# A change to a kernel

A Trainium2 kernel in raw Bass. Each change is traced through the code before it is run; then its result is given, and at the end why.

## The inputs

The reference program's inputs, by name, type and shape:

~~~text
L0_attn_x: float32 [8, 1024, 128]
L0_attn_ln_w: float32 [128]
L0_attn_ln_b: float32 [128]
L0_attn_in_proj_w: float32 [128, 800]
L0_attn_conv_w: float32 [512, 4]
L0_attn_conv_b: float32 [512]
L0_attn_dt_bias: float32 [32]
L0_attn_A_log: float32 [32]
L0_attn_D_skip: float32 [32]
L0_attn_rms_w: float32 [256]
L0_attn_out_proj_w: float32 [256, 128]
L0_attn_mlp_w1: float32 [128, 512]
L0_attn_mlp_b1: float32 [512]
L0_attn_mlp_w2: float32 [512, 128]
L0_attn_mlp_b2: float32 [128]
L0_ffn_Wr: float32 [128, 8]
L0_ffn_br: float32 [8]
L0_ffn_W1: float32 [8, 128, 512]
L0_ffn_b1: float32 [8, 512]
L0_ffn_W2: float32 [8, 512, 128]
L0_ffn_b2: float32 [8, 128]
~~~

## The kernel

This version passes the check below. Parts that the changes do not touch are left out, as marked.

~~~python
from contextlib import ExitStack
import concourse.bass as bass
from concourse import mybir
F32 = mybir.dt.float32
BF16 = mybir.dt.bfloat16
I32 = mybir.dt.int32
U32 = mybir.dt.uint32
ALU = mybir.AluOpType
ACT = mybir.ActivationFunctionType
AX = mybir.AxisListType
P = 128
SEQS, LEN, D = 8, 1024, 128
STEPS = LEN // P
TILES = SEQS * STEPS
TOKENS = SEQS * LEN
HEADS, HD, INNER, STATE = 32, 8, 256, 128
# ... lines 17 to 20 left out
CHUNK = 64
# ... lines 22 to 35 left out
def need(eng, sem, t, back=0):
    value = t + 1 - back
    if not isinstance(value, int) or value > 0:
        eng.wait_ge(sem, value)
carrier = [None]
def need_apart(eng, sem, t, back=0):
    need(eng, sem, t, back)
# ... lines 43 to 60 left out
def build(nc, x, ln_w, ln_b, in_proj_w, conv_w, conv_b, dt_bias, A_log, D_skip, rms_w, out_proj_w,
# ... lines 62 to 65 left out
    with ExitStack() as ctx:
# ... lines 67 to 71 left out
        def sem(name):
            s = nc.alloc_semaphore(name=name)
            stage_sems.append(s)
            return s
# ... lines 76 to 82 left out
        causal = sb("causal", [P, P])
# ... lines 84 to 126 left out
        minus_m, mr = sb("minus_m", [P, TILES]), sb("mean_rstd", [P, TILES])
        with ExitStack() as st:
# ... lines 129 to 134 left out
            QUARTERS = STEPS // 2
            QT = TILES // QUARTERS
            QC = QT * HEADS
            LOADS, FIRST, CONVS = 10, 5, 3
            WARM = 9
            xall = sbt("n_x", [P, TILES, D])
            hn = sbt("n_hn", [P, 2, SEQS, D])
            hc = sbt("n_hc", [P, SEQS - ONACT, D])
            stats = sbt("n_stats", [P, TILES, 6])
            sd2, scale2, sd1, shift2 = (sbt("n_" + n, [P, TILES]) for n in ("sd2", "scale2", "sd1", "shift2"))
            raws = sbt("n_raws", [P, 2, 512])
            eps2 = sbt("n_eps2", [P, 1])
            warm = sbt("n_warm", [P, 1])
            wo = sbt("n_wo", [P, 2, D])
            rmsw = sbt("n_rmsw", [P, 2])
            dtb = sbt("n_dtb", [P, HEADS])
            alog, expa, aneg = (sbt("n_" + n, [P, HEADS]) for n in ("alog", "expa", "aneg"))
            pT = [pst(f"n_pT{k}", [P, 2, 512]) for k in range(2)]
            pR, pX = pst("n_pR", [P, 512]), pst("n_pX", [P, 512])
            pE = [pst(f"n_pE{k}", [P, 512]) for k in range(2)]
            pC = [pE[0][:, :], pE[1][:, :], pT[0][:, 0, :], pT[0][:, 1, :]]
            pG = [[pT[1][:, 0, :], pT[1][:, 1, :], pR[:, :], pX[:, :]], pC]
            s_x = [sem(f"n_x{g}") for g in range(STEPS)]
            (loaded, s_first, s_zrow, s_mask, s_ident, s_ones, s_masks, s_eps, s_stat, s_agg, s_root, s_sc, s_sh, s_hna, s_hc, s_hnp,
             s_turn, s_aff, s_halo, s_raw, s_raws, s_back, s_rawr, s_min, s_exp, s_ln, s_a, s_neg, s_dt, s_da, s_pc, s_post, s_pre,
             s_pg, s_gap, s_fin, s_all, s_fold) = (
                 sem("n_" + n) for n in (
                     "loaded", "first", "zrow", "mask", "ident", "ones", "masks", "eps", "stat", "agg", "root", "sc", "sh", "hna", "hc",
                     "hnp", "turn", "aff", "halo", "raw", "raws", "back", "rawr", "min", "exp", "ln", "a", "neg", "dt", "da", "pc", "post",
                     "pre", "pg", "gap", "fin", "all", "fold"))
            s_convs, s_pu, s_whole, s_shifted = (sem("n_" + n) for n in ("convs", "pu", "whole", "shifted"))
            x_v = x.rearrange("b (s p) d -> s p b d", p=P)
            def first_pair(f):
                return f.rearrange("p (t c) -> p t c", t=2)
            def first_u(m):
                return pE[m // 2][:, 2 * P * (m % 2):2 * P * (m % 2 + 1)]
            block = st.enter_context(nc.Block())
            def group(g):
                return slice(SEQS * g, SEQS * (g + 1))
            def flat(f, q):
                return f[:, QT * q:QT * (q + 1), :].rearrange("p t h -> p (t h)")
            def flat_all(f):
                return f.rearrange("p t h -> p (t h)")
            @block.sync
            def _(sp):
                for g in range(STEPS):
                    sp.dma_start(xall[:, group(g), :], x_v[g]).then_inc(s_x[g], 16)
                for dst, src in ((w_in[:, :], in_proj_w[:, INNER:INNER + CONV]),
                                 (tap_w[:, :, :], conv_w.rearrange("(m p) k -> p m k", p=P)),
                                 (tap_b[:, :], conv_b.rearrange("(m p) -> p m", p=P))):
                    sp.dma_start(dst, src).then_inc(s_convs, 16)
                loads = [(wo[:, :, :], out_proj_w.rearrange("(c p) d -> p c d", p=P)),
                         (rmsw[:, :], rms_w.rearrange("(c p) -> p c", p=P)),
                         (dskip[:, :], D_skip.partition_broadcast(P)),
                         (w_z[:, :], in_proj_w[:, 0:INNER]),
                         (b1_col[:, :], mlp_b1.rearrange("(c p) -> p c", p=P)),
                         (brow[:, :], br.partition_broadcast(P)),
                         (b2row[:, :], mlp_b2.partition_broadcast(P)),
                         (w_m1[:, :], mlp_w1),
                         (w_m2[:, :, :], mlp_w2.rearrange("(c p) d -> p c d", p=P)),
                         (w_r[:, :], Wr)]
                assert len(loads) == LOADS
                for dst, src in loads:
                    sp.dma_start(dst, src).then_inc(loaded, 16)
                zeros = choice.rearrange("(n p r) d -> n p (r d)", p=P, r=8)
                sp.wait_ge(s_zrow, 1)
                for n in range(2 * TOKENS // (8 * P)):
                    sp.dma_start(zeros[n], zrow[:, :]).then_inc(filled, 16)
                sp.wait_ge(loaded, 16 * LOADS)
                need(sp, s_dt, QUARTERS - 1)
                sp.dma_start(decays[0], flat_all(dt)).then_inc(spilled, 16)
# ... lines 206 to 208 left out
            def _(g_):
# ... lines 210 to 216 left out
                g_.memset(causal[:, :], 1.0).then_inc(s_mask, 1)
# ... lines 218 to 237 left out
                def apply(g):
                    t = slice(SEQS * g + ONACT, SEQS * (g + 1))
                    wide = [P, SEQS - ONACT, D]
                    need(g_, s_agg, g)
                    need(g_, s_hnp, g, 1)
                    g_.tensor_tensor(hc[:, :, :], xall[:, t, :], mv[:, t, 0:1].broadcast_to(wide), ALU.subtract).then_inc(s_hc, 1)
                    need(g_, s_sc, g)
                    need(g_, s_hc, g)
                    need(g_, s_turn, g, 2)
                    g_.tensor_tensor(hn[:, g % 2, ONACT:SEQS, :], hc[:, :, :], scale2[:, t].unsqueeze(2).broadcast_to(wide),
                                     ALU.mult).then_inc(s_hnp, 1)
                def halo(g):
                    need(g_, s_aff, g)
                    g_.tensor_copy(xT[:, group(g + 1), 0:HALO], xT[:, group(g), P:XBLK]).then_inc(s_halo, 1)
                for g in range(STEPS):
                    apply(g)
                    if g >= 3:
                        halo(g - 3)
                for c in range(P // CHUNK):
                    part = causal[:, CHUNK * c:CHUNK * (c + 1)]
                    keep(part, CHUNK * c, 1, -1)
                    keep(part, -CHUNK * c, 0, 1)
                halo(STEPS - 3)
                halo(STEPS - 2)
            @block.tensor
            def _(pe):
                def idle(count):
                    for _ in range(count):
                        pe.matmul(pE[1][:, :], ones[:, :], zrow[:, 0:512], start=True, stop=True)
                def turn(g):
                    need(pe, s_hna, g)
                    need(pe, s_hnp, g)
                    need(pe, s_aff, g, 2)
                    for b in range(SEQS):
                        i = pe.transpose(pT[g % 2][:, b // 4, P * (b % 4):P * (b % 4 + 1)], hn[:, g % 2, b, :], ident[:, :])
                    i.then_inc(s_turn, 1)
                def project_first(m):
                    pe.wait_ge(s_convs, 16 * CONVS)
                    need(pe, s_aff, 0)
                    pe.matmul(first_u(m), w_in[:, P * m:P * (m + 1)], xT[:, 0:2, HALO:XBLK], start=True, stop=True).then_inc(s_pu, 1)
                def raw(q):
                    need(pe, s_aff, 2 * q + 1)
                    need(pe, s_raws, q, 1)
                    for c in range(4):
                        t = QT * q + 4 * c
                        i = pe.matmul(pR[HEADS * c:HEADS * (c + 1), :], w_dt[:, :], xT[:, t:t + 4, HALO:XBLK], start=True, stop=True)
                    i.then_inc(s_raw, 1)
                def back(q):
                    need(pe, s_raws, q)
                    need(pe, s_rawr, q, 1)
                    by_tile = pX[:, :].rearrange("p (c j h) -> p j c h", c=4, h=HEADS)
                    for j in range(4):
                        i = pe.transpose(by_tile[:, j], raws[:, q % 2, P * j:P * (j + 1)], ident[:, :])
                    i.then_inc(s_back, 1)
                def sums(q):
                    need(pe, s_da, q)
                    if q < 2:
                        pe.wait_ge(s_shifted, 6 * (q + 1))
                    if q >= 2:
                        need(pe, s_aff, STEPS - 1)
                    pe.matmul(pC[q], centre[:, :], flat(da, q), start=True, stop=True).then_inc(s_pc, 1)
                def gaps(h):
                    c0, c1, c2 = 2 * QC * h, 2 * QC * h + QC, 2 * QC * h + 2 * QC
                    da_all = flat_all(da)
                    def rows_of(r, a0, a1, bank, at, first):
                        r = slice(32 * r, 32 * (r + 1))
                        return pe.matmul(pG[h][bank][:, at:at + a1 - a0], ones[r, :], da_all[r, a0:a1], start=first, stop=not first,
                                         skip_group_check=True)
                    rows_of(0, c0, c1, 0, 0, True)
                    rows_of(1, c0, c1, 1, 0, True)
                    rows_of(2, c1, c2, 2, 0, True)
                    rows_of(3, c1 - QC // 2, c2 - QC // 2, 3, 0, True).then_inc(s_pg, 1)
                    pe.wait_ge(s_pg, 2 * h + 1)
                    rows_of(0, c1, c2, 3, 0, False)
                    rows_of(1, c1, c2, 2, 0, False)
                    rows_of(2, c0, c1, 1, 0, False)
                    if h:
                        i = rows_of(3, c0 - QC // 2, c1 - QC // 2, 0, 0, False)
                    else:
                        i = rows_of(3, 0, QC // 2, 0, QC // 2, False)
                    i.then_inc(s_pg, 1)
                pe.wait_ge(s_ones, 1)
                pe.wait_ge(s_zrow, 1)
                idle(WARM)
                pe.wait_ge(s_first, 16 * FIRST)
                pe.wait_ge(s_ident, 1)
                for g in range(STEPS):
                    if 3 <= g < 7:
                        project_first(g - 3)
                    turn(g)
                    if g >= 2 and g % 2 == 0:
                        raw(g // 2 - 1)
                    if g >= 3 and g % 2:
# ... lines 331 to 343 left out
            def _(a):
# ... lines 345 to 356 left out
                    a.activation(sd2[:, group(g)], mv[:, group(g), 1], ACT.Sqrt, bias=eps2[:, 0:1], scale=1.0 + EPS).then_inc(s_root, 1)
                def apply(g):
                    need(a, s_sh, g)
                    need(a, s_turn, g, 2)
                    for b in range(ONACT):
                        t = SEQS * g + b
                        i = a.activation(hn[:, g % 2, b, :], xall[:, t, :], ACT.Identity, bias=shift2[:, t:t + 1], scale=scale2[:, t:t + 1])
                    i.then_inc(s_hna, 1)
                def affine(g):
                    need(a, s_turn, g)
                    for h in range(2):
                        t = SEQS * g + 4 * h
                        i = a.activation(xT[:, t:t + 4, HALO:XBLK], pT[g % 2][:, h, :].rearrange("p (t c) -> p t c", c=P),
                                         ACT.Identity, bias=lnb[:, 0:1], scale=lnw[:, 0:1])
                    i.then_inc(s_aff, 1)
                def whole_tap(m):
                    need(a, s_pu, m)
                    a.activation(first_pair(cv[:, 0, m, :]), first_pair(first_u(m)), ACT.Identity,
                                 bias=tap_b[:, m:m + 1], scale=tap_w[:, m, TAPS - 1:TAPS]).then_inc(s_whole, 1)
                def kept(q):
                    need(a, s_raw, q)
                    need(a, s_back, q, 2)
                    a.activation(raws[:, q % 2, :], pR[:, :], ACT.Copy).then_inc(s_raws, 1)
                def exp(q):
                    need(a, s_min, q)
                    a.activation(flat(work, q), flat(work, q), ACT.Exp).then_inc(s_exp, 1)
                def ln(q):
                    need(a, s_exp, q)
                    a.activation(flat(work, q), flat(work, q), ACT.Ln, bias=1.0).then_inc(s_ln, 1)
                def powers(q):
                    need(a, s_pc, q)
                    a.activation(flat(pre, q), pC[q], ACT.Exp, scale=-1.0).then_inc(s_pre, 1)
# ... lines 389 to 398 stand in the diff
                        a.wait_ge(s_first, 16 * FIRST)
                    if g >= 2:
                        affine(g - 2)
                    if g >= 4 and g % 2 == 0:
# ... lines 403 to 408 stand in the diff
                exp(0)
                exp(1)
                affine(STEPS - 1)
                exp(2)
                kept(QUARTERS - 1)
                exp(3)
                for q in range(QUARTERS):
                    ln(q)
                for q in range(QUARTERS):
                    powers(q)
                for h in range(2):
                    a.wait_ge(s_pg, 2 * h + 2)
                    for dst, q, bank in ((gapA, 2 * h, 0), (gapB, 2 * h, 1), (gapB, 2 * h + 1, 2), (gapA, 2 * h + 1, 3)):
                        a.activation(flat(dst, q), pG[h][bank], ACT.Exp).then_inc(s_gap, 1)
            @block.vector
            def _(v):
                def statistics(g):
                    v.wait_ge(s_x[g], 16)
                    for b in range(SEQS):
                        i = v.bn_stats(stats[:, SEQS * g + b, :], xall[:, SEQS * g + b, :])
                    i.then_inc(s_stat, 1)
                def moments(g):
                    need(v, s_stat, g)
                    for b in range(SEQS):
                        i = v.bn_aggr(mv[:, SEQS * g + b, :], stats[:, SEQS * g + b, :])
                    i.then_inc(s_agg, 1)
                def invert(g):
                    need(v, s_root, g)
                    v.reciprocal(scale2[:, group(g)], sd2[:, group(g)]).then_inc(s_sc, 1)
                def shift(g):
                    need(v, s_sc, g)
                    need(v, s_agg, g)
                    v.scalar_tensor_tensor(out=shift2[:, group(g)], in0=mv[:, group(g), 0], scalar=-1.0, in1=scale2[:, group(g)],
                                           op0=ALU.mult, op1=ALU.mult).then_inc(s_sh, 1)
                def biased(q):
                    need(v, s_back, q)
                    v.tensor_tensor(dt[:, QT * q:QT * (q + 1), :], pX[:, :].rearrange("p (b h) -> p b h", h=HEADS),
                                    dtb[:, :].unsqueeze(1).broadcast_to([P, QT, HEADS]), ALU.add).then_inc(s_rawr, 1)
                def lesser(q):
                    need(v, s_rawr, q)
                    v.scalar_tensor_tensor(out=flat(work, q), in0=flat(dt, q), scalar=-1.0, in1=flat(dt, q),
                                           op0=ALU.mult, op1=ALU.min).then_inc(s_min, 1)
                def shifted_taps(m0):
                    need(v, s_whole, m0 + 1)
                    k = 3 * m0
                    for tap in range(TAPS - 2, -1, -1):
                        by = TAPS - 1 - tap
                        for m in (m0, m0 + 1):
                            if by > 1:
                                v.wait_ge(s_shifted, k - 1)
                            to = first_pair(cv[:, 0, m, :])[:, :, by:P]
                            v.scalar_tensor_tensor(out=to, in0=first_pair(first_u(m))[:, :, 0:P - by], scalar=tap_w[:, m, tap:tap + 1], in1=to,
                                                   op0=ALU.mult, op1=ALU.add).then_inc(s_shifted, 1)
                            k += 1
                def decay(q):
                    need(v, s_ln, q)
                    v.scalar_tensor_tensor(out=flat(dt, q), in0=flat(dt, q), scalar=0.0, in1=flat(work, q),
                                           op0=ALU.max, op1=ALU.add).then_inc(s_dt, 1)
                    need(v, s_dt, q)
                    v.tensor_tensor(da[:, QT * q:QT * (q + 1), :], dt[:, QT * q:QT * (q + 1), :],
                                    aneg[:, :].unsqueeze(1).broadcast_to([P, QT, HEADS]), ALU.mult).then_inc(s_da, 1)
                def weighted(q):
                    need(v, s_pre, q)
                    v.tensor_tensor(flat(pre, q), flat(pre, q), flat(dt, q), ALU.mult).then_inc(s_fin, 1)
                for g in range(STEPS):
                    statistics(g)
                    if g >= 1:
                        invert(g - 1)
                    moments(g)
                    if g >= 1:
                        shift(g - 1)
                    if g == 6:
                        v.wait_ge(s_first, 16 * FIRST)
                        biased(0)
                    if g == 7:
                        lesser(0)
                invert(STEPS - 1)
                shift(STEPS - 1)
# ... lines 487 to 509 left out
        with ExitStack() as st:
            st.callback(stage_over)
            G2 = 2
            PAIRS = TILES // G2
            W = G2 * P
            WI = G2 * INNER
            BACK = SEQS // G2
            def sbt(name, shape, dt=F32):
                return st.enter_context(nc.sbuf_tensor(name, shape, dt))
            def pst(name, shape=[P, 512]):
                return st.enter_context(nc.psum_tensor(name, shape, F32))
            bs = sbt("s_bs", [P, 2, W])
            cs = sbt("s_cs", [P, 3, W])
            xt = sbt("s_xt", [P, 2, WI])
            bt = sbt("s_bt", [P, 2, W])
            xa = sbt("s_xa", [P, 3, WI])
            dx = sbt("s_dx", [P, 4, WI])
            gm = sbt("s_gm", [P, 3, W])
            sa = sbt("s_sa", [P, 3, WI])
            sB = sbt("s_sb", [P, 2, WI])
            y1 = sbt("s_y1", [P, 2, WI])
            y2 = sbt("s_y2", [P, WI])
            zs = sbt("s_zs", [P, 2, WI])
            yg = sbt("s_yg", [P, 2, WI])
            sq = sbt("s_sq", [P, G2, INNER])
            yt = sbt("s_yt", [P, 2, WI])
            extremes = sbt("s_extremes", [P, 8])
            extreme = sbt("s_extreme", [P, 2])
            farther = sbt("s_farther", [P, 1])
            inverse = sbt("s_inverse", [P, 1])
            farthest = sbt("s_farthest", [P, 1])
            pU = [pst("s_pU0"), pst("s_pU1")]
            pS = [pst("s_pSa"), pst("s_pSb")]
            pTr, pG, pY, pO = (pst("s_" + n) for n in ("pTr", "pG", "pY", "pO"))
            (s_ptx, s_ptb, s_xt, s_bt, s_bs, s_cs, s_pg, s_gm, s_xa, s_dx, s_ps, s_sa, s_ua, s_sb, s_st, s_py, s_y1,
             s_y2, s_pz, s_zs, s_yg, s_sq, s_pyt, s_yt, s_po, s_o) = (sem("s_" + n) for n in (
                 "ptx", "ptb", "xt", "bt", "bs", "cs", "pg", "gm", "xa", "dx", "ps", "sa", "ua", "sb", "st", "py", "y1",
                 "y2", "pz", "zs", "yg", "sq", "pyt", "yt", "po", "o"))
# ... lines 548 to 554 stand in the diff
                    for lag, stage in stages:
                        if 0 <= i - lag < PAIRS:
                            stage(i - lag)
            def heads(ap):
                return ap.rearrange("p (h c) -> p h c", c=HD)
            def spread(f, p):
                return f[:, G2 * p:G2 * (p + 1), :].rearrange("p t h -> p (t h)").unsqueeze(2).broadcast_to([P, G2 * HEADS, HD])
            def columns(m):
                return pU[m % 2][:, 0:G2 * XBLK].rearrange("p (t c) -> p t c", c=XBLK)
            def by_tile(ap):
                return ap.rearrange("p (t c) -> p t c", t=G2)
            def mine(p):
                q = G2 * (p % BACK)
                return state[:, q:q + G2, :].rearrange("p t c -> p (t c)")
            @block.sync
            def _(sp):
                sp.dma_start(x_first[:, :, :], x.rearrange("b (s p) d -> s p b d", p=P)[0]).then_inc(s_xf, 16)
            @block.gpsimd
            def _(g):
                def carry_a(p):
                    need(g, s_py, p, 3)
                    need(g, s_ua, p, 3)
                    need(g, s_st, p, BACK)
                    g.tensor_tensor(heads(sa[:, p % 3, :]), heads(mine(p)), spread(gapA, p), ALU.mult).then_inc(s_sa, 1)
                def scale(p):
                    need(g, s_xt, p)
                    need(g, s_py, p, 3)
                    g.tensor_tensor(heads(xa[:, p % 3, :]), heads(xt[:, p % 2, :]), spread(pre, p), ALU.mult).then_inc(s_xa, 1)
                def skip(p):
                    need(g, s_y2, p, 4)
                    g.tensor_tensor(dx[:, p % 4, :].rearrange("p (t h c) -> p t h c", t=G2, c=HD),
                                    xt[:, p % 2, :].rearrange("p (t h c) -> p t h c", t=G2, c=HD),
                                    dskip[:, :].unsqueeze(1).unsqueeze(3).broadcast_to([P, G2, HEADS, HD]), ALU.mult).then_inc(s_dx, 1)
                def gated(p):
                    need(g, s_y1, p)
                    need(g, s_dx, p)
                    need(g, s_yg, p, 1)
                    g.tensor_tensor(y2[:, :], y1[:, p % 2, :], dx[:, p % 4, :], ALU.add).then_inc(s_y2, 1)
                    need(g, s_y2, p)
                    need(g, s_zs, p)
# ... lines 595 to 600 stand in the diff
                staged([(1, carry_a), (1, scale), (3, gated), (1, skip)])
            @block.tensor
            def _(pe):
                def project(m):
                    def stage(p):
                        if p == 0:
                            return
                        if m < 2:
                            need(pe, s_tap[3][m + 2], p, 2)
                        else:
                            need(pe, s_tap[3][m - 2], p, 1)
                        pe.matmul(pU[m % 2][:, 0:G2 * XBLK], w_in[:, P * m:P * (m + 1)],
                                  xT[:, G2 * p:G2 * (p + 1), :].rearrange("p t c -> p (t c)"), start=True, stop=True).then_inc(s_u[m], 1)
                    return stage
                def turn_x(p):
                    need(pe, s_bt, p, 1)
                    need(pe, s_tap[3][0], p, 1)
                    need(pe, s_tap[3][1], p, 1)
                    for t in range(G2):
                        for m in range(2):
                            i = pe.transpose(pTr[:, INNER * t + P * m:INNER * t + P * (m + 1)], cv[:, p % 2, m, P * t:P * (t + 1)], ident[:, :])
                    i.then_inc(s_ptx, 1)
                def turn_b(p):
                    need(pe, s_xt, p)
                    need(pe, s_tap[3][2], p, 1)
                    for t in range(G2):
                        i = pe.transpose(pTr[:, P * t:P * (t + 1)], cv[:, p % 2, 2, P * t:P * (t + 1)], ident[:, :])
                    i.then_inc(s_ptb, 1)
                def gram(p):
                    need(pe, s_bs, p)
# ... lines 631 to 638 stand in the diff
                    for t in range(G2):
                        i = pe.matmul(pG[:, INNER * t:INNER * (t + 1)], xT[:, G2 * p + t, HALO:XBLK], w_z[:, :], start=True, stop=True)
                    i.then_inc(s_pz, 1)
                def states(p):
                    need(pe, s_bt, p)
                    need(pe, s_xa, p)
                    need(pe, s_st, p, 1)
                    for t in range(G2):
                        for c in range(2):
                            r = slice(CHUNK * c, CHUNK * (c + 1))
                            i = pe.matmul(pS[c][:, INNER * t:INNER * (t + 1)], bt[r, p % 2, P * t:P * (t + 1)],
                                          xa[r, p % 3, INNER * t:INNER * (t + 1)], start=True, stop=True)
                    i.then_inc(s_ps, 1)
                def outputs(p):
                    need(pe, s_gm, p)
                    need(pe, s_y1, p, 1)
                    for t in range(G2):
                        n = slice(INNER * t, INNER * (t + 1))
                        pe.matmul(pY[:, n], gm[:, p % 3, P * t:P * (t + 1)], xa[:, p % 3, n], start=(t == 0), stop=False,
                                  skip_group_check=True)
                    need(pe, s_sa, p)
                    need(pe, s_sb, p)
                    for t in range(G2):
                        n = slice(INNER * t, INNER * (t + 1))
                        for c, carried in enumerate((sa[:, p % 3, n], sB[:, p % 2, n])):
                            r = slice(CHUNK * c, CHUNK * (c + 1))
                            i = pe.matmul(pY[r, n], cs[:, p % 3, P * t + CHUNK * c:P * t + CHUNK * (c + 1)], carried, start=False, stop=True,
                                          skip_group_check=True)
                    i.then_inc(s_py, 1)
                def turn_out(p):
                    need(pe, s_yg, p)
                    need(pe, s_o, p, 1)
                    for c in range(2 * G2):
                        i = pe.transpose(pO[:, P * c:P * (c + 1)], yg[:, p % 2, P * c:P * (c + 1)], ident[:, :])
                    i.then_inc(s_pyt, 1)
                def out_project(p):
                    need(pe, s_yt, p)
                    for t in range(G2):
# ... lines 677 to 686 left out
            def _(a):
                def first_tap(m):
                    def stage(p):
# ... lines 690 to 699 left out
                        a.activation(by_tile(cv[:, p % 2, m, :]), columns(m)[:, :, 0:P], ACT.Identity,
                                     bias=tap_b[:, m:m + 1], scale=tap_w[:, m, 0:1]).then_inc(s_tap[0][m], 1)
                    return stage
                def silu_b(p):
                    need(a, s_tap[3][2], p, 1)
                    need(a, s_pg, p, 2)
                    a.activation(bs[:, p % 2, :], cv[:, p % 2, 2, :], ACT.Silu).then_inc(s_bs, 1)
                def silu_c(p):
                    need(a, s_tap[3][3], p, 1)
                    need(a, s_py, p, 3)
                    a.activation(cs[:, p % 3, :], cv[:, p % 2, 3, :], ACT.Silu).then_inc(s_cs, 1)
# ... lines 711 to 715 left out
                def silu_bt(p):
                    need(a, s_ptb, p)
                    need(a, s_ps, p, 2)
                    a.activation(bt[:, p % 2, :], pTr[:, 0:W], ACT.Silu).then_inc(s_bt, 1)
                def silu_z(p):
                    need(a, s_pz, p)
                    need(a, s_yg, p, 2)
                    a.activation(zs[:, p % 2, :], pG[:, 0:WI], ACT.Silu).then_inc(s_zs, 1)
# ... lines 724 to 727 left out
                def squares(p):
                    for t in range(G2):
                        need(a, s_sq, G2 * p + t, G2)
                        a.activation(sq[:, t, :], yg[:, p % 2, INNER * t:INNER * (t + 1)], ACT.Square,
                                     accum_out=ssq[:, G2 * p + t:G2 * p + t + 1]).then_inc(s_sq, 1)
                def projected(p):
                    need(a, s_po, p)
                    if p == 0:
                        a.wait_ge(spilled, 32)
                    a.activation(proj[:, G2 * p:G2 * (p + 1), :].rearrange("p t d -> p (t d)"), pO[:, 0:W], ACT.Copy).then_inc(s_o, 1)
                def residual_first(p):
                    q = p - PAIRS + FRONT
                    if q < 0:
                        return
                    if q == 0:
                        a.wait_ge(s_xf, 16)
                        a.wait_ge(s_mm, 1)
                    for i in range(2):
                        t = 2 * q + i
                        a.activation(res[:, q, i, :], x_first[:, t, :], ACT.Identity, bias=minus_m[:, t:t + 1], scale=rstd[:, t:t + 1])
                staged([(0, first_tap(0)), (0, first_tap(1)), (1, silu_b), (1, silu_c), (5, projected), (1, silu_x), (0, first_tap(2)),
                        (0, first_tap(3)), (1, silu_bt), (4, turned), (4, squares), (2, silu_z), (2, residual_first)])
            @block.vector
            def _(v):
                def taps(m0):
                    def stage(p):
                        if p == 0:
                            return
                        for tap in range(1, TAPS):
                            for m in (m0, m0 + 1):
                                need(v, s_tap[tap - 1][m], p, 1)
                                v.scalar_tensor_tensor(out=by_tile(cv[:, p % 2, m, :]), in0=columns(m)[:, :, tap:tap + P],
                                                       scalar=tap_w[:, m, tap:tap + 1], in1=by_tile(cv[:, p % 2, m, :]),
                                                       op0=ALU.mult, op1=ALU.add).then_inc(s_tap[tap][m], 1)
                    return stage
# ... lines 763 to 770 stand in the diff
                    v.tensor_tensor(pS[0][:, 0:WI], sa[:, p % 3, :], pS[0][:, 0:WI], ALU.add).then_inc(s_ua, 1)
                def carry_b(p):
                    need(v, s_ua, p)
                    need(v, s_py, p, 2)
                    v.tensor_tensor(heads(sB[:, p % 2, :]), heads(pS[0][:, 0:WI]), spread(gapB, p), ALU.mult).then_inc(s_sb, 1)
                def add_b(p):
                    need(v, s_sb, p)
                    v.tensor_tensor(mine(p), sB[:, p % 2, :], pS[1][:, 0:WI], ALU.add).then_inc(s_st, 1)
                def scaled(p):
                    need(v, s_py, p)
                    need(v, s_y2, p, 2)
                    v.tensor_tensor(heads(y1[:, p % 2, :]), heads(pY[:, 0:WI]), spread(post, p), ALU.mult).then_inc(s_y1, 1)
                def extremes_of(p):
                    if 4 <= p < 12:
                        k = p - 4
                        part = post[:, TILES // 4 * (k // 2):TILES // 4 * (k // 2 + 1), :].rearrange("p t h -> p (t h)")
                        v.tensor_reduce(extremes[:, 4 * (k % 2) + k // 2:4 * (k % 2) + k // 2 + 1], part, AX.X,
                                        ALU.min if k % 2 else ALU.max).then_inc(s_far, 1)
                    if p == 14:
                        v.wait_ge(s_far, 8)
                        v.tensor_reduce(extreme[:, 0:1], extremes[:, 0:4], AX.X, ALU.max).then_inc(s_ext, 1)
                        v.tensor_reduce(extreme[:, 1:2], extremes[:, 4:8], AX.X, ALU.min).then_inc(s_ext, 1)
                    if p == 15:
                        v.wait_ge(s_ext, 2)
                        v.reciprocal(inverse[:, :], extreme[:, 1:2]).then_inc(s_inv, 1)
                    if p == 16:
                        v.wait_ge(s_inv, 1)
                        v.tensor_tensor(farther[:, :], inverse[:, :], extreme[:, 0:1], ALU.max).then_inc(s_all, 1)
                staged([(0, extremes_of), (0, taps(0)), (1, mask), (3, scaled), (0, taps(2)), (2, add_a), (2, carry_b), (2, add_b)])
                v.wait_ge(s_row, 1)
                v.tensor_reduce(farthest[0:1, :], pTr[0:1, 0:P], AX.X, ALU.max).then_inc(s_all, 1)
                v.wait_ge(s_all, 2)
# ... lines 803 to 805 left out
        with nc.If(is_steep > 0):
            with ExitStack() as st:
# ... lines 808 to 816 left out
                xs, bs, cs, bt, ud, ed, wt = (sbt("g_" + n, [P, P]) for n in ("xs", "bs", "cs", "bt", "ud", "ed", "wt"))
# ... lines 818 to 824 left out
                pTr, pG, pD, pY, pS, pO = (pst("g_" + n) for n in ("pTr", "pG", "pD", "pY", "pS", "pO"))
                (s_masks, s_const, s_done, s_u, s_tap, s_xs, s_b, s_c, s_z, s_pz, s_ptr, s_xt, s_bt, s_da, s_sums, s_exp, s_pg,
                 s_g, s_xd, s_xr, s_dx, s_ud, s_pd, s_ed, s_w, s_py, s_pi, s_ps, s_dec, s_ya, s_yb, s_yc, s_yg, s_pyt, s_yt,
                 s_po) = (sem("g_" + n) for n in (
# ... lines 829 to 831 left out
                s_dts = sem("g_dts")
# ... lines 833 to 837 left out
                def over_channels(f):
                    return f.unsqueeze(2).broadcast_to([P, HEADS, HD])
# ... lines 840 to 856 left out
                def _(pe):
                    pe.wait_ge(s_masks, 4)
                    with pe.Fori(0, TILES) as t:
# ... lines 860 to 866 left out
                        pe.matmul(pG[:, P:P + INNER], xs[:, :], w_z[:, :], start=True, stop=True).then_inc(s_pz, 1)
# ... lines 868 to 880 left out
                        pe.matmul(pG[:, 0:P], bs[:, :], cs[:, :], start=True, stop=True).then_inc(s_pg, 1)
# ... lines 882 to 889 left out
                        pe.matmul(pS[:, 0:INNER], cs[:, :], at_tile(state, t & (SEQS - 1)), start=True, stop=True).then_inc(s_pi, 1)
# ... lines 891 to 902 left out
                def _(a):
                    with a.Fori(0, TILES) as t:
# ... lines 905 to 910 left out
                        a.activation(zs[:, :], pG[:, P:P + INNER], ACT.Silu).then_inc(s_z, 1)
# ... lines 912 to 914 left out
                        a.activation(bs[:, :], cv[:, 2, :], ACT.Silu).then_inc(s_b, 1)
                        a.activation(cs[:, :], cv[:, 3, :], ACT.Silu).then_inc(s_c, 1)
# ... lines 917 to 930 left out
                def _(v):
# ... lines 932 to 936 left out
                    with v.Fori(0, TILES) as t:
# ... lines 938 to 954 left out
                        v.tensor_tensor(gram_[:, :], pG[:, 0:P], upto[:, :], ALU.mult).then_inc(s_g, 1)
# ... lines 956 to 974 left out
        with ExitStack() as st:
# ... lines 976 to 999 left out
            s_x = [sem(f"m_x{k}") for k in range(2)]
            (s_r, s_res, s_h0, s_h0b, s_pT, s_hT, s_ph, s_h1a, s_h1b, s_pm, s_at, s_un, s_x1, s_xl, s_keep, s_px, s_xlT, s_pl,
             s_lg, s_hn) = (sem("m_" + n) for n in (
                 "r", "res", "h0", "h0b", "pT", "hT", "ph", "h1a", "h1b", "pm", "at", "un", "xone", "xl", "keep", "px",
                 "xlT", "pl", "lg", "hn"))
            s_ph2 = sem("m_ph2")
            s_extra2 = sem("m_extra2")
            s_st = [sem(f"m_st{i}") for i in range(3)]
            s_var = [sem(f"m_var{i}") for i in range(3)]
            s_sd = [sem(f"m_sd{i}") for i in range(3)]
            s_rs = [sem(f"m_rs{i}") for i in range(3)]
# ... lines 1011 to 1026 left out
            def _(g_):
                def residual_bias(g, m):
                    need_apart(g_, s_h0, g)
                    need_apart(g_, s_at, g, 8)
                    g_.tensor_tensor(h0b[:, m], h0[:, m % NB], b2row[:, :].unsqueeze(1).broadcast_to([P, G, D]), ALU.add).then_inc(s_h0b, 1)
# ... lines 1032 to 1075 left out
            def _(v):
# ... lines 1077 to 1132 left out
                def logit(g, m):
                    need(v, s_pl, g)
                    v.tensor_tensor(tiles(logits, g), pL[:, 0:G * EXPERTS].rearrange("p (a e) -> p a e", e=EXPERTS),
                                    brow[:, :].unsqueeze(1).broadcast_to([P, G, EXPERTS]), ALU.add).then_inc(s_lg, 1)
# ... lines 1137 to 1187 left out
        with ExitStack() as st:
# ... lines 1189 to 1209 left out
            s_hot, s_mm, s_rows = sem("r_hot"), sem("r_mm"), sem("r_rows")
            s_here, s_high, s_low, s_bits = (sem("r_" + n) for n in ("here", "high", "low", "bits"))
# ... lines 1212 to 1225 left out
            pG, pC, pI = pst("r_pG"), pst("r_pC"), pst("r_pI")
            s_c, s_v, s_ex, s_exp, s_q, s_pg, s_tot, s_end, s_off, s_pos, s_pi, s_go = (
                sem("r_" + n) for n in ("c", "v", "ex", "exp", "q", "pg", "tot", "end", "off", "pos", "pi", "go"))
            s_digit, s_cand, s_later, s_found, s_cnt_v, s_cnt_a, s_hi, s_low_i, s_lo, s_fine = (
                sem("r_" + n) for n in ("digit", "cand", "later", "found", "cnt_v", "cnt_a", "hi", "low_i", "lo", "fine"))
# ... lines 1231 to 1247 left out
            def twice(ap, i, width):
                return ap[:, bass.ds(SET * i, SET), :].unsqueeze(2).broadcast_to([P, SET, width // 2, 2])
            def counted(ap, width):
                return ap[:, :].rearrange("p (c two) -> p c two", two=2).unsqueeze(1).broadcast_to([P, SET, width // 2, 2])
            def paired(ap):
                return ap.rearrange("p s (c two) -> p s c two", two=2)
            def over_e(ap):
                return ap.unsqueeze(2).broadcast_to([P, TILES, E])
# ... lines 1256 to 1258 left out
            def _(g):
# ... lines 1260 to 1272 left out
                for b_, s_, m_ in ((0, -16, 1), (15, 16, -1)):
                    g.affine_select(out=se, in_=se, compare_op=ALU.is_ge, fill=0.0, base=b_, pattern=[[s_, E], [0, 16]],
# ... lines 1275 to 1299 left out
            def _(a):
# ... lines 1301 to 1313 left out
                def low_digit(j, k):
                    i = 4 * j + k
                    need(a, s_mm, i, 4)
# ... lines 1317 to 1320 left out
            def _(pe):
                for q in range(4):
                    pe.wait_ge(s_q, q + 1)
                    pe.transpose(pG[:, P * q:P * (q + 1)], gq[:, q, :], ident[:, :]).then_inc(s_pg, 1)
# ... lines 1325 to 1336 left out
                def place(j, k):
# ... lines 1338 to 1345 left out
                    ins.then_inc(s_mm, 1)
                sets(pe, place)
            @block.vector
            def _(v):
# ... lines 1350 to 1354 left out
                def first_of(first, weight):
                    link(v.tensor_tensor(w[:, :, :], eq[:, :, :], rev[:, :].unsqueeze(1).broadcast_to([P, TILES, E]), ALU.mult))
# ... lines 1357 to 1382 left out
                link(v.tensor_copy(gT[:, :], pG[:, :]))
# ... lines 1384 to 1459 left out
                for c, f in enumerate((f1, f2)):
# ... lines 1461 to 1464 left out
                    link(v.tensor_copy(lane_of[:, TILES * c:TILES * (c + 1), :], part_i[:, :].unsqueeze(2).broadcast_to([P, TILES, 2])))
                    link(v.tensor_scalar(part_i[:, :], slot[:, :], 7, None, ALU.logical_shift_right))
                    link(v.tensor_copy(col_of[:, TILES * c:TILES * (c + 1), :], part_i[:, :].unsqueeze(2).broadcast_to([P, TILES, 2])))
                def mark(j, k):
# ... lines 1469 to 1471 left out
                    need(v, s_mm, i, 4)
# ... lines 1473 to 1476 left out
                v.wait_ge(s_mm, SETS)
# ... lines 1478 to 1492 left out
        with ExitStack() as st:
# ... lines 1494 to 1532 left out
            s_in = [sem(f"c_in{g}") for g in range(GROUPS)]
            (s_ys2, s_st, s_var, s_nm, s_sd, s_rs, s_sh, s_yna, s_ot, s_out) = (
                sem("c_" + n) for n in ("ys", "st", "var", "minus", "sd", "rs", "shift", "yna", "ot", "out"))
# ... lines 1536 to 1538 left out
            def of_group(g):
                return slice(first_tile[g], first_tile[g + 1])
# ... lines 1541 to 1551 left out
            s_we = [sem("e_we0"), sem("e_we1")]
            s_xg = [sem(f"e_xg{k}") for k in range(RING)]
            s_scat = [sem(f"e_scat{k}") for k in range(RING)]
            (s_rows, s_turned, s_bias, s_g1, s_g2, s_gate, s_pt, s_xgT, s_ph, s_h, s_po, s_o, s_pb, s_yo) = (
                sem("e_" + n) for n in ("rows", "turned", "bias", "g1", "g2", "gate", "pt", "xgT", "ph", "h", "po", "o", "pb", "yo"))
# ... lines 1557 to 1561 left out
            def columns(n):
                return slice(starts[n], starts[n + 1])
# ... lines 1564 to 1684 left out
            def _(v):
# ... lines 1686 to 1698 left out
                def results(n):
# ... lines 1700 to 1704 left out
                    v.tensor_tensor(yo[:, k, 0:w, :], pB[:, 0:P * w].rearrange("p (i d) -> p i d", d=D),
                                    gate[:, k, 0:w].unsqueeze(2).broadcast_to([P, w, D]), ALU.mult).then_inc(s_yo, 1)
# ... lines 1707 to 1744 left out
~~~

## The check

Each version is built for the chip and then run in the instruction-level simulator with its race detector on. The run must end, and the outputs must be finite and agree with the reference within bounds. A version can fail by a data race, a semaphore race, a deadlock, NaN or inf, wrong values, a read of memory that it has not written, or a refusal by the build. The simulator fills memory that was never written with NaN and refuses most reads of bytes that still belong to an earlier tile.

## Change 1, to the kernel above

~~~diff
--- before.py
+++ after.py
@@ -389,10 +389,10 @@
                     a.activation(flat(post, q), pC[q], ACT.Exp).then_inc(s_post, 1)
                 for g in range(STEPS):
                     root(g)
-                    if g == 4:
+                    if g == 5:
                         a.wait_ge(s_convs, 16 * CONVS)
-                    if g >= 4:
-                        whole_tap(g - 4)
+                    if g >= 5:
+                        whole_tap(g - 5)
                     if g >= 1:
                         apply(g - 1)
                     if g == 2:
@@ -403,6 +403,7 @@
                         kept(g // 2 - 2)
                 apply(STEPS - 1)
                 affine(STEPS - 2)
+                whole_tap(3)
                 kept(QUARTERS - 2)
                 a.activation(sd1[:, :], mv[:, :, 1], ACT.Sqrt, bias=eps[:, 0:1]).then_inc(s_root, 1)
                 a.activation(expa[:, :], alog[:, :], ACT.Exp).then_inc(s_a, 1)
@@ -548,7 +549,7 @@
             s_u, s_tap0, s_tap1, s_tap2, s_tap3 = ([sem(f"s_{n}{m}") for m in range(4)] for n in ("u", "ta", "tb", "tc", "td"))
             s_tap = [s_tap0, s_tap1, s_tap2, s_tap3]
             s_far, s_ext, s_inv, s_all, s_row = (sem("s_" + n) for n in ("far", "ext", "inv", "all", "row"))
-            s_xf, s_mr, s_mm = (sem("s_" + n) for n in ("xfirst", "mr", "mm"))
+            s_xf, s_mr, s_mm, s_gz = (sem("s_" + n) for n in ("xfirst", "mr", "mm", "gzero"))
             block = st.enter_context(nc.Block())
             def staged(stages):
                 for i in range(PAIRS + max(lag for lag, _ in stages)):
@@ -595,6 +596,7 @@
                     need(g, s_sq, G2 * p + 1, 2 * G2)
                     need(g, s_pyt, p, 2)
                     g.tensor_tensor(yg[:, p % 2, :], y2[:, :], zs[:, p % 2, :], ALU.mult).then_inc(s_yg, 1)
+                g.memset(gm[:, :, :], 0.0).then_inc(s_gz, 1)
                 g.tensor_tensor(mr[:, :], mean[:, :], rstd[:, :], ALU.mult).then_inc(s_mr, 1)
                 g.wait_ge(s_mr, 1)
                 g.tensor_scalar(minus_m[:, :], mr[:, :], -1.0, None, ALU.mult).then_inc(s_mm, 1)
@@ -631,8 +633,9 @@
                     need(pe, s_cs, p)
                     need(pe, s_zs, p, 2)
                     for t in range(G2):
-                        r = slice(P * t, P * (t + 1))
-                        i = pe.matmul(pG[:, r], bs[:, p % 2, r], cs[:, p % 3, r], start=True, stop=True)
+                        for c in range(P // CHUNK):
+                            r = slice(P * t + CHUNK * c, P * t + CHUNK * (c + 1))
+                            i = pe.matmul(pG[CHUNK * c:CHUNK * (c + 1), r], bs[:, p % 2, r], cs[:, p % 3, r], start=True, stop=True)
                     i.then_inc(s_pg, 1)
                 def project_z(p):
                     need(pe, s_gm, p + 1 if p + 1 < PAIRS else p)
@@ -763,8 +766,13 @@
                 def mask(p):
                     need(v, s_pg, p)
                     need(v, s_py, p, 3)
-                    v.tensor_tensor(by_tile(gm[:, p % 3, :]), by_tile(pG[:, 0:W]), causal[:, :].unsqueeze(1).broadcast_to([P, G2, P]),
-                                    ALU.mult).then_inc(s_gm, 1)
+                    if p == 0:
+                        v.wait_ge(s_gz, 1)
+                    for c in range(P // CHUNK):
+                        r = slice(CHUNK * c, CHUNK * (c + 1))
+                        i = v.tensor_tensor(by_tile(gm[r, p % 3, :])[:, :, r], by_tile(pG[r, 0:W])[:, :, r],
+                                            causal[r, r].unsqueeze(1).broadcast_to([CHUNK, G2, CHUNK]), ALU.mult)
+                    i.then_inc(s_gm, 1)
                 def add_a(p):
                     need(v, s_ps, p)
                     need(v, s_sa, p)
~~~

### Trace

1. The hunks, in order.
- Hunk 1: ScalarE `whole_tap` moves from g-4 (g≥4) to g-5 (g≥5); the `s_convs` wait moves to g == 5. Touches `s_pu`, `s_whole`, `cv[:, 0, m]`, `pE`.
- Hunk 2: `whole_tap(3)` added after `affine(STEPS - 2)`.
- Hunk 3: new semaphore `s_gz`.
- Hunk 4: GpSimd `memset(gm[:, :, :], 0.0)`, increments `s_gz`.
- Hunk 5: `gram` becomes four matmuls, each 64 partitions × 64 columns of `pG`, partitions 0-63 or 64-127; `s_pg` on the last.
- Hunk 6: `mask` becomes two VectorE ops on diagonal blocks, waits `s_gz` at p == 0; `s_gm` on the last.

2. Count of `whole_tap`. Before: g = 4..7 gives m = 0..3. After: g = 5, 6, 7 gives m = 0, 1, 2, and the added call gives m = 3. `s_whole` still climbs 1..4 in the order of m. `shifted_taps(0)` needs `s_whole` ≥ 2, `shifted_taps(2)` needs ≥ 4; both values are reached. The `s_convs` wait at g == 5 stands before `whole_tap(0)`, so `tap_w` and `tap_b` are loaded.

3. Does the delay close a cycle? `whole_tap(m)` waits `s_pu` ≥ m+1, from `project_first(m)` at PE trip g = m+3, which needs only `s_convs` and `s_aff` ≥ 1 plus PE's earlier work, `turn(m+2)` at the latest. ScalarE issues `apply(m+2)` at trip m+3, ahead of trip m+5. Each wait now comes later in the stream, so it is easier to meet. Who waits on the delayed `s_whole`? VectorE's `shifted_taps` is absent from the printed loop over g, so it is called after `shift(STEPS - 1)`, in left-out lines 487-509. Before `whole_tap(3)` ScalarE runs `apply(7)`, needing `s_sh` ≥ 8 from `shift(7)` (printed, ahead of those lines), and `affine(6)`, needing `s_turn` ≥ 7. `turn(6)` needs `s_hna` ≥ 7, `s_hnp` ≥ 7, `s_aff` ≥ 5; ahead of it on PE lie `raw`, and `back`, which needs `s_rawr` from `biased`; `back(1)` at g = 5 at the earliest needs `biased(0)`, printed at g == 6. `sums` waits on `s_shifted`, but also on `s_da`, which follows `ln(q)`, issued after `whole_tap(3)`. No printed line forms a cycle; lines 331-343 are left out.

4. PSUM bank of `first_u`. m = 0, 1 share `pE[0]`; m = 2, 3 share `pE[1]`. Can ScalarE read m while PE writes m+1 in the same bank? After the change `whole_tap(0)` is at trip 5, after `affine(2)` (trip 4, waits `s_turn` ≥ 3) and before `affine(3)`. `project_first(1)` is issued at PE trip 4, after `turn(3)` and before `turn(4)`. So `s_turn` ≥ 3 is known at `whole_tap(0)`, which covers only `turn(2)`.

5. Following it. In ScalarE trip 5 the order is `root(5)`, `whole_tap(0)`, `apply(4)`, `affine(3)`. Waits seen so far: `need(a, s_turn, g, 2)` in `apply(3)` gives `s_turn` ≥ 2; `affine(2)` gives ≥ 3; `kept(0)` at trip 4 gives `need(a, s_raw, 0)`, and `raw(0)` is issued at PE trip 2. `s_pu` ≥ 1 covers `project_first(0)`, PE trip 3. None covers `project_first(1)` at PE trip 4. That matmul follows `turn(3)`, which needs `apply(3)` from ScalarE trip 4, with `back(0)` possibly between (needs `kept(0)`). So the write of columns 256-511 of `pE[0]` can run while ScalarE reads columns 0-255 in trip 5.

6. Compare with the order before. `whole_tap(0)` stood at trip 4, before `apply(3)`. `apply(3)` raises `s_hna` to 4 and `turn(3)` waits on it; `project_first(1)` follows `turn(3)` on PE. The read of m = 0 was thus issued ahead of an instruction on which the write of m = 1 depends: read, `apply(3)`, `s_hna`, `turn(3)`, write. ScalarE's queue is strict FIFO. That chain kept the two engines apart in the bank. After the change the read comes after `apply(3)`, `affine(2)` and `kept(0)`, the last ScalarE signals PE needs before `project_first(1)`; the next, `apply(4)`, gates only `turn(4)`, which is after the write. The chain is gone in both directions.

7. Same for `pE[1]`. `whole_tap(2)` at trip 7 waits `s_pu` ≥ 3. `project_first(3)` is at PE trip 6, after `turn(5)`, gated by `apply(5)` at ScalarE trip 6. Before trip 7 ScalarE knows `s_turn` ≥ 5 (`affine(4)`) and `s_raw` ≥ 2 (`kept(1)`, `raw(1)` at PE trip 4). Again unordered. `whole_tap(1)` and `whole_tap(3)` wait for their own write, the last by `project_first` in each bank, and are clean. The Trainium skill, "PSUM — Partial Sum Buffer", states that a TensorE write and a ScalarE read on one bank and quadrant collide even at disjoint columns, and that PSUM must be guarded by bank. All 128 partitions are involved here. The bytes are disjoint, so this is a bank conflict, not a byte race.

8. New gram matmuls. Operands: K = 128 partitions, stationary 64 columns, moving 64 columns, output starting at partition 0 or 64. These are column tiles with the same rows, and the same page allows column tiles into one bank on disjoint partitions. Each has `start=True, stop=True`; clearing bits leaves data. `states` and `outputs` show 64-partition slices in use. t = 1, c = 1: r = 192..255, partitions 64-127. Legal and in bounds. MATMULs complete in program order, so `s_pg` on the last covers all four.

9. New `mask`. c = 0 reads `pG[0:64]` columns 0-63 and 128-191; c = 1 reads `pG[64:128]` columns 64-127 and 192-255: exactly what step 8 writes. Input, `causal[r, r]` and output start on one partition; only one SBUF input. The two ops write disjoint partitions, and `s_gm` rises once per p as before.

10. Off-diagonal blocks of `gm`. They hold the memset's zero in all three slots; nothing printed overwrites them. `outputs(0)` waits `s_gm` ≥ 1, behind `s_gz` ≥ 1, and later trips follow in order, so the memset is complete before any access. Values match if `causal` is zero off the diagonal blocks. The loop `for c in range(P // CHUNK)` applies two `keep` calls per chunk, consistent with that; `keep` itself is left out. The memset's GpSimd neighbour writes `mr`, a different tensor.

11. Weighing. The second stage closes: `s_gz` guards the new zeros, and counts are unchanged. No deadlock follows from printed lines. The first stage loses the chain that separated `whole_tap(0)` from `project_first(1)` in `pE[0]`, and `whole_tap(2)` from `project_first(3)` in `pE[1]`. Nothing printed orders these pairs, and the first is met at ScalarE trip 5. The uncertainty is whether the detector works per bank, since the columns differ. The forecast is a PSUM bank conflict reported as a data race.

Verdict before the run: it fails with a data race (chance of passing: 35 in 100).

### Result

The version failed with a data race.

~~~text
PsumBankConflict: PSUM bank conflict (core 0): Activation READ(n_pE0) and the earlier PE WRITE(n_pE0) both use PSUM bank 6, partitions 0-31, and nothing orders them: the earlier instruction is PE instruction #51 and engine Activation is only synchronized with PE instructions through #38.
Prior Instruction I-278 :  PE Matmult wait:S[n_aff]>=1 out=[dt.float32@n_pE0_set+256:[[512, 128], [1, 256]]] in=[dt.float32@arena_set+3:[[9432, 128], [131, 2], [1, 128]], dt.float32@w_in_set+128:[[512, 128], [1, 128]]] start_tensor_calc=True stop_tensor_calc=True tile_size=(128, 128) tile_position=(0, 0)  update:S[n_pu]++1
Current Instruction I-447 : ACT Activation wait:S[n_pu]>=1 out=[dt.float32@s_cv_set:[[2048, 128], [1, 256]]] in=[dt.float32@n_pE0_set:[[512, 128], [1, 256]], dt.float32@tap_b_set:[[4, 128], [1, 1]], dt.float32@tap_w_set+3:[[16, 128], [1, 1]], 0] func=ActivationFunctionType.Identity  update:S[n_whole]++1
~~~

## Trying a fix

Steps 4 to 7 found this: I-278, PE #51, is `project_first(1)` writing `n_pE0` from column 256; I-447 is `whole_tap(0)`, knowing PE only through #38. Bank 6 is shared. Each even `whole_tap` must wait for its pair's second `s_pu`, which mends `whole_tap(2)` too.

~~~diff
--- before.py
+++ after.py
@@ -371,5 +371,5 @@
                     i.then_inc(s_aff, 1)
                 def whole_tap(m):
-                    need(a, s_pu, m)
+                    need(a, s_pu, m | 1)
                     a.activation(first_pair(cv[:, 0, m, :]), first_pair(first_u(m)), ACT.Identity,
                                  bias=tap_b[:, m:m + 1], scale=tap_w[:, m, TAPS - 1:TAPS]).then_inc(s_whole, 1)
~~~

The waits become `s_pu` ≥ 2, 2, 4, 4, so both writes of a bank end before its first read. `project_first(1)` needs ScalarE only through trip 4, and `project_first(3)` only through trip 6, so trips 5 and 7 should not deadlock, although lines 331-343 are left out. The remaining risk is a fault in the new `gram`, `mask` or `gm` zeros that this stop hid; their waits and shapes look sound. Chance of passing: 85 in 100.

The patched version passed the check.

The pass confirms the forecast: the waits for `s_pu` ≥ 2, 2, 4, 4 bring no deadlock, and no hidden fault shows (the patched version was not run on a chip). The patch cures the fault. In `pE[0]` and `pE[1]`, the only overlap that it rules out, of `whole_tap(0)` with `project_first(1)` and of `whole_tap(2)` with `project_first(3)`, is the conflict itself. "must wait" is too strong: by the printed lines, `project_first(1)` and `project_first(3)` could instead wait for `s_whole` ≥ 1 and ≥ 3 (not run).

## Why change 1 failed

The rule is that of the Trainium skill, "PSUM — Partial Sum Buffer": two engines on one bank × quadrant collide even at disjoint columns. Before the change, `apply(3)`, issued after `whole_tap(0)`, gated `turn(3)` and so the write; `apply(5)` did the same for `whole_tap(2)`. By that page a chip is harmed whenever the accesses overlap: status 1004 and mostly wrong reads (not run).

The trace in hindsight. The forecast before the first run was right. Steps 4 and 5 decided it, with step 6's lost chain through `apply(3)`.

Step 6 is false in one item: it lists `affine(2)` among "the last ScalarE signals PE needs before `project_first(1)`". `affine(2)` raises `s_aff` to 3; `turn(3)` and `raw(0)` need only ≥ 2. Step 3's "`turn(m+2)` at the latest" is false too: by the printed loop `raw(0)` follows `turn(2)` ahead of `project_first(0)`, and `raw(1)` follows `turn(4)` ahead of `project_first(2)`. They wait for `affine(1)`, and for `affine(3)` and `kept(0)`, all issued before the `whole_tap` concerned, so step 3's finding of no deadlock stands.

The message settles step 11's doubt: the detector works per bank. No run shows step 7's pair.

Step 3 rested on left-out lines for the calls of `back` and `shifted_taps`; step 10 rested on the left-out `keep`. The patched version keeps the new `gram` and `mask`, which supports step 10 in the simulator only.

To carry over. When a PSUM access is moved in its engine's stream, list every access by another engine to the same bank and 32-partition quadrant, whatever its columns, and check whether the old position was ordered only through the semaphore of an instruction that the access has now passed.
